# Reworked prologue: transpose order, shared-weight split and replication, engine warm-up, and the interleave of the last tiles

A Trainium2 kernel in raw Bass, reviewed for correctness before it was run.

## The reference

~~~python
import numpy as np
import jax
import jax.numpy as jnp
def _softmax(x, axis=-1):
    return jax.nn.softmax(x, axis=axis)
def _gelu(x):
    return jax.nn.gelu(x, approximate=True)
def _silu(x):
    return jax.nn.silu(x)
def _sigmoid(x):
    return jax.nn.sigmoid(x)
def _layernorm(x, axis=-1, eps=1e-05):
    m = jnp.mean(x, axis=axis, keepdims=True)
    v = jnp.var(x, axis=axis, keepdims=True)
    return (x - m) / jnp.sqrt(v + eps)
def _scatter_add(tgt, idx, src, axis=0):
    return tgt.at[idx].add(src)
def _segment_sum(src, seg, n):
    return jax.ops.segment_sum(src, seg, n)
kernel_name = 'mk_cond_resid_d1_seqx_r4_2056f0'
def setup_inputs(seed: int=0):
    np.random.seed(seed)
    _w = jnp.asarray
    def _rec_inputs():
        import jax
        import jax.numpy as jnp
        _rk = jax.random.key(seed)
        x = -0.000125 + 0.9999 * jax.random.normal(jax.random.fold_in(_rk, 1), (32, 256, 256), jnp.float32)
        _lenS = 256 - jax.random.randint(jax.random.fold_in(_rk, 7), (32,), 0, max(1, 256 // 4) + 1, jnp.int32)
        _lenS2 = 256 - jax.random.randint(jax.random.fold_in(_rk, 8), (32,), 0, max(1, 256 // 4) + 1, jnp.int32)
        itok_B_0_15 = jax.random.randint(jax.random.fold_in(_rk, 11), (32,), 0, 16, jnp.int32)
        return (x, itok_B_0_15)
    x, itok_B_0_15 = _rec_inputs()
    def _L0_cond_setup():
        import jax, jax.numpy as jnp
        import numpy as np
        B, N, DIM = (32, 256, 256)
        HID = 1024
        PART = 64
        OUT = 256
        SHARED = OUT - PART
        E = 16
        key = jax.random.key(seed)
        ks = jax.random.split(key, 8)
        s = 0.02
        return {'x': jax.random.normal(ks[0], (B, N, DIM), dtype=jnp.float32), 'indices': jax.random.randint(ks[1], (B,), 0, E, dtype=jnp.int64), 'fc1_w': jax.random.normal(ks[2], (HID, DIM), dtype=jnp.float32) * s, 'fc1_b': jnp.zeros((HID,), dtype=jnp.float32), 'fc2_w': jax.random.normal(ks[3], (SHARED, HID), dtype=jnp.float32) * s, 'fc2_b': jnp.zeros((SHARED,), dtype=jnp.float32), 'experts_w': jax.random.normal(ks[4], (E, PART, HID), dtype=jnp.float32) * s, 'experts_b': jnp.zeros((E, PART), dtype=jnp.float32)}
    _L0_cond_all = _L0_cond_setup()
    _L0_cond_in = {k: v for k, v in _L0_cond_all.items() if k in ('fc1_w', 'fc1_b', 'fc2_w', 'fc2_b', 'experts_w', 'experts_b')}
    del _L0_cond_all
    return {'x': x, 'itok_B_0_15': itok_B_0_15, 'L0_cond_fc1_w': _L0_cond_in['fc1_w'], 'L0_cond_fc1_b': _L0_cond_in['fc1_b'], 'L0_cond_fc2_w': _L0_cond_in['fc2_w'], 'L0_cond_fc2_b': _L0_cond_in['fc2_b'], 'L0_cond_experts_w': _L0_cond_in['experts_w'], 'L0_cond_experts_b': _L0_cond_in['experts_b']}
def reference(x, itok_B_0_15, L0_cond_fc1_w, L0_cond_fc1_b, L0_cond_fc2_w, L0_cond_fc2_b, L0_cond_experts_w, L0_cond_experts_b):
    import jax
    import jax.numpy as jnp
    def _L0_cond_ref(x, indices, fc1_w, fc1_b, fc2_w, fc2_b, experts_w, experts_b):
        import jax, jax.numpy as jnp
        import numpy as np
        B, N, DIM = (32, 256, 256)
        HID = 1024
        PART = 64
        OUT = 256
        SHARED = OUT - PART
        E = 16
        h = jax.nn.gelu(jnp.einsum('bnd,hd->bnh', x, fc1_w) + fc1_b, approximate=False)
        shared = jnp.einsum('bnh,sh->bns', h, fc2_w) + fc2_b
        We = experts_w[indices]
        be = experts_b[indices]
        expert_x = jnp.einsum('bnh,bph->bnp', h, We) + be[:, None, :]
        return jnp.concatenate([shared, expert_x], axis=-1)
    x = x + _L0_cond_ref(x, itok_B_0_15, L0_cond_fc1_w, L0_cond_fc1_b, L0_cond_fc2_w, L0_cond_fc2_b, L0_cond_experts_w, L0_cond_experts_b)
    return x
_drawn_inputs = setup_inputs
def setup_inputs(seed=0):
    import zlib
    import numpy as np
    out = dict(_drawn_inputs(seed))
    spreads = {'L0_cond_fc1_b': (0.0, 0.1), 'L0_cond_fc2_b': (0.0, 0.1), 'L0_cond_experts_b': (0.0, 0.1)}
    factors = {}
    for name, (base, spread) in spreads.items():
        noise = np.random.default_rng([zlib.crc32(name.encode()), seed]).standard_normal(out[name].shape)
        drawn = base * np.exp(spread * noise) if base else spread * noise
        out[name] = jnp.asarray(drawn.astype(out[name].dtype))
    for name, factor in factors.items():
        out[name] = (out[name] * factor).astype(out[name].dtype)
    return out
~~~

## The kernel before

This version passed the check below.

~~~python
from contextlib import ExitStack
import concourse.bass as bass
from concourse import mybir
FP32 = mybir.dt.float32
FP32R = mybir.dt.float32r
ALU = mybir.AluOpType
ACT = mybir.ActivationFunctionType
HI, LO = 0, 1
def cond_mlp_residual(nc, x, index, fc1_w, fc1_b, fc2_w, fc2_b, experts_w, experts_b, out):
    P = 128
    ROWS, SEQ, DIM = x.shape
    HID = fc1_w.shape[0]
    SHARED = fc2_w.shape[0]
    E, PART = experts_w.shape[0], experts_w.shape[1]
    OUT = SHARED + PART
    B = 2
    T = SEQ // P
    TILES = B * T
    TOK = TILES * P
    BLOCKS = ROWS // B
    D = DIM // P
    K = HID // P
    HALF = K // 2
    BANK = 512
    FC1_BANKS = 4
    x_blocks = x.rearrange("(n b) (p t) d -> n p b (t d)", b=B, t=T)
    out_blocks = out.rearrange("(n b) (p t) d -> n p b (t d)", b=B, t=T)
    ctx = ExitStack()
    with ctx:
        def sbuf(name, shape, dtype=FP32):
            return ctx.enter_context(nc.sbuf_tensor(name, shape, dtype))
        def psum(name, shape):
            return ctx.enter_context(nc.psum_tensor(name, shape, FP32))
        def sem(name):
            return ctx.enter_context(nc.semaphore(name))
        w1t = sbuf("w1t", [P, D, 2, HID], FP32R)
        w2t = sbuf("w2t", [P, 2, B, K, 2 * OUT], FP32R)
        xt = sbuf("xt", [P, 2, D, 2, TOK], FP32R)
        ht = sbuf("ht", [P, 2, 2, K, TOK], FP32R)
        gelu = sbuf("gelu", [P, 2, 2 * TOK])
        x_in = sbuf("x_in", [P, 2, B, T * DIM])
        resid = sbuf("resid", [P, 2, B, T * DIM])
        e_in = sbuf("e_in", [P, 2, HID])
        w2_in = sbuf("w2_in", [P, 2, HID])
        bias = sbuf("bias", [P, 2, B, OUT])
        ident = sbuf("ident", [P, P])
        b1_in = sbuf("b1_in", [K, P])
        b1 = sbuf("b1", [P, K])
        index_sb = sbuf("index_sb", [1, ROWS], mybir.dt.int32)
        w1_in = resid[:, :, :, :].rearrange("p a b (t d) -> p (a b t) d", d=DIM)
        fc1_ps = psum("fc1_ps", [P, FC1_BANKS, BANK])
        acc_ps = psum("acc_ps", [P, 2, BANK])
        tr_ps = psum("tr_ps", [P, 2, BANK])
        w1_loaded = [sem(f"w1_loaded{n}") for n in range(2)]
        w2_loaded = sem("w2_loaded")
        b1_loaded = sem("b1_loaded")
        b2_loaded = sem("b2_loaded")
        index_loaded = sem("index_loaded")
        x_loaded = [sem(f"x_loaded{n}") for n in range(2)]
        e_loaded = [sem(f"e_loaded{n}") for n in range(2)]
        be_loaded = [sem(f"be_loaded{n}") for n in range(2)]
        stored = [sem(f"stored{n}") for n in range(2)]
        ident_zeroed = sem("ident_zeroed")
        ident_ready = sem("ident_ready")
        tr_filled = sem("tr_filled")
        tr_hi = sem("tr_hi")
        tr_lo = sem("tr_lo")
        acc_filled = sem("acc_filled")
        acc_hi = sem("acc_hi")
        acc_drained = sem("acc_drained")
        fc1_filled = sem("fc1_filled")
        gelu_done = sem("gelu_done")
        h_hi = sem("h_hi")
        h_lo = sem("h_lo")
        w2_copied = sem("w2_copied")
        resid_ready = sem("resid_ready")
        cross_added = sem("cross_added")
        TR_W1 = {(0, 0): 0, (0, 1): 1, (1, 0): 4, (1, 1): 5}
        TR_X0, TR_E0, TR_X1, TR_FIRST = 2, 6, 8, 10
        ACC_FIRST = 1 + K // 2
        PAIRS = (BLOCKS - 4) // 2
        block = ctx.enter_context(nc.Block())
        @block.sync
        def _(sp):
            def expert_numbers(row):
                return [sp.value_load(index_sb[0:1, bass.ds(row + b, 1)], min_val=0, max_val=E - 1)
                        for b in range(B)]
            def load_experts(par, experts):
                for b, e in enumerate(experts):
                    sp.dma_start(e_in[b * PART:(b + 1) * PART, par, :],
                                 experts_w[bass.ds(e, 1), :, :].rearrange("o p h -> (o p) h"))\
                        .then_inc(e_loaded[par], 16)
                    sp.dma_start(bias[:, par, b, SHARED:OUT],
                                 experts_b[bass.ds(e, 1), :].to_broadcast([P, PART]))\
                        .then_inc(be_loaded[par], 16)
            def load_x(i, par):
                sp.dma_start(x_in[:, par, :, :], x_blocks[i]).then_inc(x_loaded[par], 16)
            def step(i, par, x_ahead=True, e_ahead=True):
                nxt = 1 - par
                if e_ahead:
                    experts = expert_numbers(B * (i + 2))
                    sp.wait_ge(tr_filled, TR_FIRST + 4 * i - 2)
                    load_experts(par, experts)
                if x_ahead:
                    sp.wait_ge(tr_filled, TR_FIRST + 4 * i)
                    sp.wait_ge(resid_ready, i + 2)
                    load_x(i + 3, nxt)
                for b in range(B):
                    sp.wait_ge(acc_drained, ACC_FIRST + TILES * i + T * (b + 1))
                    sp.dma_start(out_blocks[i][:, b, :], resid[:, par, b, :])\
                        .then_inc(stored[par], 16)
            w1_v = fc1_w.rearrange("(c p) d -> p c d", p=P)
            sp.dma_start(w1_in[:, 0:HALF, :], w1_v[:, 0:HALF, :]).then_inc(w1_loaded[0], 16)
            sp.dma_start(w1_in[:, HALF:K, :], w1_v[:, HALF:K, :]).then_inc(w1_loaded[1], 16)
            sp.dma_start(w2_in[:, 0, :], fc2_w[0:P, :]).then_inc(w2_loaded, 16)
            sp.dma_start(w2_in[0:SHARED - P, 1, :], fc2_w[P:SHARED, :]).then_inc(w2_loaded, 16)
            sp.wait_ge(index_loaded, 16)
            load_experts(0, expert_numbers(0))
            load_x(1, 1)
            load_experts(1, expert_numbers(B))
            sp.wait_ge(tr_filled, TR_X0 + 2)
            sp.wait_ge(resid_ready, 1)
            load_x(2, 0)
            step(0, 0)
            with sp.Fori(0, PAIRS) as m:
                step(2 * m + 1, 1)
                step(2 * m + 2, 0)
            step(BLOCKS - 3, 1, x_ahead=False)
            step(BLOCKS - 2, 0, x_ahead=False, e_ahead=False)
            step(BLOCKS - 1, 1, x_ahead=False, e_ahead=False)
            for par in range(2):
                sp.wait_ge(stored[par], 16 * B * BLOCKS // 2)
        @block.gpsimd
        def _(pool):
            def residual(i, par, use):
                pool.wait_ge(x_loaded[par], 16 * (use + 1))
                pool.wait_ge(be_loaded[par], 16 * B * (use + 1))
                pool.wait_ge(stored[par], 16 * B * use)
                nc.gpsimd.tensor_tensor(
                    resid[:, par, :, :].rearrange("p b (t d) -> p b t d", t=T),
                    x_in[:, par, :, :].rearrange("p b (t d) -> p b t d", t=T),
                    bias[:, par, :, :].unsqueeze(2).to_broadcast([P, B, T, OUT]),
                    ALU.add).then_inc(resid_ready, 1)
            nc.gpsimd.memset(ident[:, :], 0.0).then_inc(ident_zeroed, 1)
            pool.wait_ge(ident_zeroed, 1)
            nc.gpsimd.affine_select(out=ident[:, :], in_=ident[:, :], compare_op=ALU.not_equal,
                                    fill=1.0, base=0, pattern=[[-1, P]], channel_multiplier=1)\
                .then_inc(ident_ready, 1)
            pool.wait_ge(tr_filled, TR_W1[1, 1] + 1)
            pool.wait_ge(b2_loaded, 16 * 2 * B)
            residual(0, 0, 0)
            pool.wait_ge(acc_drained, ACC_FIRST)
            for par, b in ((0, 1), (1, 0), (1, 1)):
                for part in (HI, LO):
                    cols = slice(part * OUT, part * OUT + SHARED)
                    nc.gpsimd.tensor_copy(w2t[:, par, b, :, cols],
                                          w2t[:, 0, 0, :, cols].bitcast(FP32))\
                        .then_inc(w2_copied, 1)
            residual(1, 1, 0)
            with pool.Fori(0, PAIRS) as m:
                residual(2 * m + 2, 0, m + 1)
                residual(2 * m + 3, 1, m + 1)
            residual(BLOCKS - 2, 0, BLOCKS // 2 - 1)
            residual(BLOCKS - 1, 1, BLOCKS // 2 - 1)
        @block.scalar
        def _(act):
            def transposed_hi(dst, src, n):
                act.wait_ge(tr_filled, n + 1)
                nc.scalar.activation(dst, src, ACT.Copy).then_inc(tr_hi, 1)
            def experts_hi(par, n, half, bank):
                transposed_hi(
                    w2t[:, par, :, half * HALF:(half + 1) * HALF, SHARED:OUT],
                    tr_ps[:, bank, :].rearrange("p (k b c) -> p b k c", k=HALF, b=B), n)
            def x_hi(par, n, d, bank):
                transposed_hi(xt[:, par, d, HI, :], tr_ps[:, bank, :], n)
            def w1_hi(half, d):
                n = TR_W1[half, d]
                transposed_hi(w1t[:, d, HI, half * HALF * P:(half + 1) * HALF * P],
                              tr_ps[:, n % 2, :], n)
            def shared_hi(f):
                act.wait_ge(acc_filled, f + 1)
                k = 2 * (f - 1)
                nc.scalar.activation(
                    w2t[:, 0, 0, k:k + 2, 0:SHARED],
                    acc_ps[:, f % 2, :].rearrange("p (k c) -> p k c", k=2)[:, :, 0:SHARED],
                    ACT.Copy).then_inc(acc_hi, 1)
            def chunk(i, par, j):
                n = K * i + j
                r = j // 2
                act.wait_ge(fc1_filled, n + 1)
                if j % 2 == 0 and not (isinstance(i, int) and i == 0 and r < 2):
                    act.wait_ge(h_lo, HALF * i + r - 1)
                half = slice((j % 2) * TOK, (j % 2 + 1) * TOK)
                nc.scalar.activation(gelu[:, r % 2, half], fc1_ps[:, j % FC1_BANKS, :],
                                     ACT.Gelu, bias=b1[:, j:j + 1]).then_inc(gelu_done, 1)
                if j % 2 == 1:
                    act.wait_ge(gelu_done, n + 1)
                    nc.scalar.activation(
                        ht[:, par, HI, 2 * r:2 * r + 2, :].rearrange("p k t -> p (k t)"),
                        gelu[:, r % 2, :], ACT.Copy).then_inc(h_hi, 1)
            def step(i, par, x_ahead=True):
                first = TR_FIRST + 4 * i
                for j in range(K):
                    if j in (0, 2):
                        experts_hi(1 - par, first + j // 2, j // 2, j // 2)
                    if j in (4, 6) and x_ahead:
                        x_hi(par, first + j // 2, j // 2 - 2, j // 2 - 2)
                    chunk(i + 1, 1 - par, j)
            act.dma_start(index_sb[:, :], index.rearrange("(o n) -> o n", o=1))\
                .then_inc(index_loaded, 16)
            act.dma_start(x_in[:, 0, :, :], x_blocks[0]).then_inc(x_loaded[0], 16)
            act.dma_start(b1_in[:, :], fc1_b.rearrange("(k p) -> k p", p=P))\
                .then_inc(b1_loaded, 16)
            for par in range(2):
                for b in range(B):
                    act.dma_start(bias[:, par, b, 0:SHARED],
                                  fc2_b.rearrange("(o n) -> o n", o=1).to_broadcast([P, SHARED]))\
                        .then_inc(b2_loaded, 16)
            w1_hi(0, 0)
            w1_hi(0, 1)
            for d in range(D):
                x_hi(0, TR_X0 + d, d, d)
            act.wait_ge(acc_drained, 1)
            for j in range(K):
                if j == 1:
                    w1_hi(1, 0)
                    w1_hi(1, 1)
                if j in (3, 4, 5, 6):
                    shared_hi(j - 2)
                if j == 6:
                    experts_hi(0, TR_E0, 0, 0)
                if j == 7:
                    experts_hi(0, TR_E0 + 1, 1, 1)
                chunk(0, 0, j)
            for d in range(D):
                x_hi(1, TR_X1 + d, d, d)
            step(0, 0)
            with act.Fori(0, PAIRS) as m:
                step(2 * m + 1, 1)
                step(2 * m + 2, 0)
            step(BLOCKS - 3, 1)
            step(BLOCKS - 2, 0, x_ahead=False)
        @block.vector
        def _(dve):
            def transposed_lo(dst, src, hi, n):
                dve.wait_ge(tr_hi, n + 1)
                nc.vector.tensor_tensor(dst, src, hi.bitcast(FP32), ALU.subtract)\
                    .then_inc(tr_lo, 1)
            def experts_lo(par, n, half, bank):
                ks = slice(half * HALF, (half + 1) * HALF)
                transposed_lo(
                    w2t[:, par, :, ks, OUT + SHARED:2 * OUT],
                    tr_ps[:, bank, :].rearrange("p (k b c) -> p b k c", k=HALF, b=B),
                    w2t[:, par, :, ks, SHARED:OUT], n)
            def x_lo(par, n, d, bank):
                transposed_lo(xt[:, par, d, LO, :], tr_ps[:, bank, :], xt[:, par, d, HI, :], n)
            def w1_lo(half, d):
                n = TR_W1[half, d]
                cols = slice(half * HALF * P, (half + 1) * HALF * P)
                transposed_lo(w1t[:, d, LO, cols], tr_ps[:, n % 2, :], w1t[:, d, HI, cols], n)
            def shared_lo(f):
                dve.wait_ge(acc_hi, f)
                k = 2 * (f - 1)
                nc.vector.tensor_tensor(
                    w2t[:, 0, 0, k:k + 2, OUT:OUT + SHARED],
                    acc_ps[:, f % 2, :].rearrange("p (k c) -> p k c", k=2)[:, :, 0:SHARED],
                    w2t[:, 0, 0, k:k + 2, 0:SHARED].bitcast(FP32), ALU.subtract)\
                    .then_inc(acc_drained, 1)
            def pair_lo(i, par, r):
                dve.wait_ge(h_hi, HALF * i + r + 1)
                nc.vector.tensor_tensor(
                    ht[:, par, LO, 2 * r:2 * r + 2, :].rearrange("p k t -> p (k t)"),
                    gelu[:, r % 2, :],
                    ht[:, par, HI, 2 * r:2 * r + 2, :].rearrange("p k t -> p (k t)").bitcast(FP32),
                    ALU.subtract).then_inc(h_lo, 1)
            def tile_out(i, par, t):
                q = TILES * i + t
                bank = (ACC_FIRST + t) % 2
                dst = resid[:, par, t // T, (t % T) * DIM:(t % T + 1) * DIM]
                dve.wait_ge(acc_filled, ACC_FIRST + q + 1)
                if t == 0:
                    dve.wait_ge(resid_ready, i + 1)
                nc.vector.tensor_tensor(dst, acc_ps[:, bank, OUT:2 * OUT], dst, ALU.add)\
                    .then_inc(cross_added, 1)
                dve.wait_ge(cross_added, q + 1)
                nc.vector.tensor_tensor(dst, acc_ps[:, bank, 0:OUT], dst, ALU.add)\
                    .then_inc(acc_drained, 1)
            def step(i, par, x_ahead=True):
                first = TR_FIRST + 4 * i
                for j in range(K):
                    if j in (0, 2):
                        experts_lo(1 - par, first + j // 2, j // 2, j // 2)
                    if j in (4, 6) and x_ahead:
                        x_lo(par, first + j // 2, j // 2 - 2, j // 2 - 2)
                    if j % 2 == 1:
                        pair_lo(i + 1, 1 - par, j // 2)
                        tile_out(i, par, j // 2)
            w1_lo(0, 0)
            w1_lo(0, 1)
            for d in range(D):
                x_lo(0, TR_X0 + d, d, d)
            dve.wait_ge(acc_filled, 1)
            nc.vector.tensor_copy(b1[:, :], acc_ps[:, 0, 0:K]).then_inc(acc_drained, 1)
            for j in range(K):
                if j == 1:
                    w1_lo(1, 0)
                    w1_lo(1, 1)
                if j in (3, 4, 5, 6):
                    shared_lo(j - 2)
                if j == 6:
                    experts_lo(0, TR_E0, 0, 0)
                if j == 7:
                    experts_lo(0, TR_E0 + 1, 1, 1)
                if j % 2 == 1:
                    pair_lo(0, 0, j // 2)
            for d in range(D):
                x_lo(1, TR_X1 + d, d, d)
            step(0, 0)
            with dve.Fori(0, PAIRS) as m:
                step(2 * m + 1, 1)
                step(2 * m + 2, 0)
            step(BLOCKS - 3, 1)
            step(BLOCKS - 2, 0, x_ahead=False)
            for t in range(TILES):
                tile_out(BLOCKS - 1, 1, t)
        @block.tensor
        def _(pe):
            def transpose_bank(n, bank, pieces):
                if not (isinstance(n, int) and n < 2):
                    pe.wait_ge(tr_lo, n - 1)
                for c, piece in enumerate(pieces):
                    last = nc.tensor.transpose(tr_ps[:, bank, c * P:(c + 1) * P], piece,
                                               ident[:, :])
                last.then_inc(tr_filled, 1)
            def w1_bank(half, d):
                n = TR_W1[half, d]
                pe.wait_ge(w1_loaded[half], 16)
                transpose_bank(n, n % 2, [w1_in[:, c, d * P:(d + 1) * P]
                                          for c in range(half * HALF, (half + 1) * HALF)])
            def x_bank(par, use, n, d, bank):
                if d == 0:
                    pe.wait_ge(x_loaded[par], 16 * (use + 1))
                transpose_bank(n, bank, [
                    x_in[:, par, t // T, (t % T) * DIM + d * P:(t % T) * DIM + (d + 1) * P]
                    for t in range(TILES)])
            def experts_bank(par, use, n, half, bank):
                if half == 0:
                    pe.wait_ge(e_loaded[par], 16 * B * (use + 1))
                transpose_bank(n, bank, [e_in[:, par, k * P:(k + 1) * P]
                                         for k in range(half * HALF, (half + 1) * HALF)])
            def shared_bank(f):
                if f == 1:
                    pe.wait_ge(w2_loaded, 32)
                else:
                    pe.wait_ge(acc_drained, f - 1)
                for c in range(2):
                    k = 2 * (f - 1) + c
                    ks = slice(k * P, (k + 1) * P)
                    at = c * (BANK // 2)
                    nc.tensor.transpose(acc_ps[:, f % 2, at:at + P], w2_in[:, 0, ks], ident[:, :])
                    last = nc.tensor.transpose(acc_ps[:, f % 2, at + P:at + SHARED],
                                               w2_in[0:SHARED - P, 1, ks],
                                               ident[0:SHARED - P, 0:SHARED - P])
                last.then_inc(acc_filled, 1)
            def stage2_chunk(i, par, j):
                n = K * i + j
                if not (isinstance(i, int) and i == 0 and j < FC1_BANKS):
                    pe.wait_ge(gelu_done, n - FC1_BANKS + 1)
                js = slice(j * P, (j + 1) * P)
                terms = [(d, w, v) for d in range(D) for w, v in ((HI, HI), (HI, LO), (LO, HI))]
                for at, (d, w, v) in enumerate(terms):
                    last = nc.tensor.matmul(fc1_ps[:, j % FC1_BANKS, :], w1t[:, d, w, js],
                                            xt[:, par, d, v, :],
                                            start=(at == 0), stop=(at == len(terms) - 1))
                last.then_inc(fc1_filled, 1)
            def stage3_half(i, par, t, half):
                q = TILES * i + t
                bank = (ACC_FIRST + t) % 2
                if half == 0:
                    pe.wait_ge(acc_drained, ACC_FIRST + q - 1)
                if t == 0:
                    pe.wait_ge(h_lo, HALF * i + (half + 1) * HALF // 2)
                ts = slice(t * P, (t + 1) * P)
                for k in range(half * HALF, (half + 1) * HALF):
                    nc.tensor.matmul(acc_ps[:, bank, :], ht[:, par, HI, k, ts],
                                     w2t[:, par, t // T, k, :], start=(k == 0), stop=False)
                    last = nc.tensor.matmul(acc_ps[:, bank, OUT:2 * OUT], ht[:, par, LO, k, ts],
                                            w2t[:, par, t // T, k, 0:OUT],
                                            start=False, stop=(k == K - 1))
                if half == 1:
                    last.then_inc(acc_filled, 1)
            def step(i, par, e_use, x_use, x_ahead=True):
                first = TR_FIRST + 4 * i
                for j in range(K):
                    if j in (0, 2):
                        experts_bank(1 - par, e_use, first + j // 2, j // 2, j // 2)
                    if j in (4, 6) and x_ahead:
                        x_bank(par, x_use, first + j // 2, j // 2 - 2, j // 2 - 2)
                    if j == 0:
                        pe.wait_ge(tr_lo, first)
                    stage2_chunk(i + 1, 1 - par, j)
                    stage3_half(i, par, j // 2, j % 2)
            pe.wait_ge(ident_ready, 1)
            pe.wait_ge(b1_loaded, 16)
            nc.tensor.transpose(acc_ps[:, 0, 0:K], b1_in[:, :], ident[0:K, 0:K])\
                .then_inc(acc_filled, 1)
            w1_bank(0, 0)
            w1_bank(0, 1)
            for d in range(D):
                x_bank(0, 0, TR_X0 + d, d, d)
            pe.wait_ge(tr_lo, TR_X0 + D)
            for j in range(K):
                if j == 1:
                    w1_bank(1, 0)
                    w1_bank(1, 1)
                if j in (3, 4, 5, 6):
                    shared_bank(j - 2)
                if j == 4:
                    pe.wait_ge(tr_lo, TR_W1[1, 1] + 1)
                if j in (6, 7):
                    experts_bank(0, 0, TR_E0 + j - 6, j - 6, j - 6)
                stage2_chunk(0, 0, j)
            for d in range(D):
                x_bank(1, 0, TR_X1 + d, d, d)
            pe.wait_ge(w2_copied, 6)
            step(0, 0, 0, 1)
            with pe.Fori(0, PAIRS) as m:
                step(2 * m + 1, 1, m + 1, m + 1)
                step(2 * m + 2, 0, m + 1, m + 2)
            step(BLOCKS - 3, 1, BLOCKS // 2 - 1, BLOCKS // 2 - 1)
            step(BLOCKS - 2, 0, BLOCKS // 2 - 1, 0, x_ahead=False)
            for t in range(TILES):
                for half in range(2):
                    stage3_half(BLOCKS - 1, 1, t, half)
_INS = ["x", "itok_B_0_15", "L0_cond_fc1_w", "L0_cond_fc1_b", "L0_cond_fc2_w", "L0_cond_fc2_b",
        "L0_cond_experts_w", "L0_cond_experts_b"]
def kernel(**inputs):
    import numpy as np
    import concourse.bacc as bacc
    from concourse.bass_utils import run_bass_kernel_spmd
    nc = bacc.Bacc("TRN2", target_bir_lowering=False, num_devices=1)
    arrays, args = {}, []
    for name in _INS:
        a = np.ascontiguousarray(inputs[name])
        arrays[f"in_{name}"] = a
        args.append(nc.dram_tensor(f"in_{name}", a.shape, mybir.dt.from_np(a.dtype),
                                   kind="ExternalInput").ap())
    out = nc.dram_tensor("out", arrays["in_x"].shape, FP32, kind="ExternalOutput").ap()
    cond_mlp_residual(nc, *args, out)
    r = run_bass_kernel_spmd(nc, [arrays], core_ids=[0])
    return r.results[0]["out"]
~~~

## The change

The change shortens the start-up and the tail of the two-row pipelined MLP. The first x block is transposed ahead of the fc1 weights, block 1's x transposes move into the first fc1 loop, and block 0's expert transposes move after it. The shared fc2 split moves wholly to the Vector engine. Its replication moves from GpSimd to two Vector copies and four SP-queue DMAs, and the PE waits for each copy only where it is first read. Dummy matmuls and a dummy Gelu warm the PE clock and load the activation table early, and the last block interleaves two tiles per half.

~~~diff
--- before.py
+++ after.py
@@ -22,8 +22,9 @@
     K = HID // P
     HALF = K // 2
     BANK = 512
     FC1_BANKS = 4
+    WARM = 8
     x_blocks = x.rearrange("(n b) (p t) d -> n p b (t d)", b=B, t=T)
     out_blocks = out.rearrange("(n b) (p t) d -> n p b (t d)", b=B, t=T)
     ctx = ExitStack()
     with ctx:
@@ -65,19 +66,21 @@
         tr_filled = sem("tr_filled")
         tr_hi = sem("tr_hi")
         tr_lo = sem("tr_lo")
         acc_filled = sem("acc_filled")
-        acc_hi = sem("acc_hi")
+        shared_hi = sem("shared_hi")
         acc_drained = sem("acc_drained")
         fc1_filled = sem("fc1_filled")
         gelu_done = sem("gelu_done")
         h_hi = sem("h_hi")
         h_lo = sem("h_lo")
-        w2_copied = sem("w2_copied")
+        row_copied = sem("row_copied")
+        odd_copied = sem("odd_copied")
+        gelu_loaded = sem("gelu_loaded")
         resid_ready = sem("resid_ready")
         cross_added = sem("cross_added")
-        TR_W1 = {(0, 0): 0, (0, 1): 1, (1, 0): 4, (1, 1): 5}
-        TR_X0, TR_E0, TR_X1, TR_FIRST = 2, 6, 8, 10
+        TR_X0, TR_X1, TR_E0, TR_FIRST = 0, 6, 8, 10
+        TR_W1 = {(0, 0): 2, (0, 1): 3, (1, 0): 4, (1, 1): 5}
         ACC_FIRST = 1 + K // 2
         PAIRS = (BLOCKS - 4) // 2
         block = ctx.enter_context(nc.Block())
         @block.sync
@@ -109,16 +112,23 @@
                     sp.wait_ge(acc_drained, ACC_FIRST + TILES * i + T * (b + 1))
                     sp.dma_start(out_blocks[i][:, b, :], resid[:, par, b, :])\
                         .then_inc(stored[par], 16)
             w1_v = fc1_w.rearrange("(c p) d -> p c d", p=P)
+            sp.dma_start(x_in[:, 0, :, :], x_blocks[0]).then_inc(x_loaded[0], 16)
             sp.dma_start(w1_in[:, 0:HALF, :], w1_v[:, 0:HALF, :]).then_inc(w1_loaded[0], 16)
             sp.dma_start(w1_in[:, HALF:K, :], w1_v[:, HALF:K, :]).then_inc(w1_loaded[1], 16)
             sp.dma_start(w2_in[:, 0, :], fc2_w[0:P, :]).then_inc(w2_loaded, 16)
             sp.dma_start(w2_in[0:SHARED - P, 1, :], fc2_w[P:SHARED, :]).then_inc(w2_loaded, 16)
             sp.wait_ge(index_loaded, 16)
+            load_x(1, 1)
             load_experts(0, expert_numbers(0))
-            load_x(1, 1)
             load_experts(1, expert_numbers(B))
+            sp.wait_ge(acc_drained, ACC_FIRST)
+            for b in range(B):
+                for cols in (slice(0, SHARED), slice(OUT, OUT + SHARED)):
+                    sp.dma_start(w2t[:, 1, b, :, cols].bitcast(FP32),
+                                 w2t[:, 0, 0, :, cols].bitcast(FP32))\
+                        .then_inc(odd_copied, 16)
             sp.wait_ge(tr_filled, TR_X0 + 2)
             sp.wait_ge(resid_ready, 1)
             load_x(2, 0)
             step(0, 0)
@@ -148,15 +158,8 @@
                 .then_inc(ident_ready, 1)
             pool.wait_ge(tr_filled, TR_W1[1, 1] + 1)
             pool.wait_ge(b2_loaded, 16 * 2 * B)
             residual(0, 0, 0)
-            pool.wait_ge(acc_drained, ACC_FIRST)
-            for par, b in ((0, 1), (1, 0), (1, 1)):
-                for part in (HI, LO):
-                    cols = slice(part * OUT, part * OUT + SHARED)
-                    nc.gpsimd.tensor_copy(w2t[:, par, b, :, cols],
-                                          w2t[:, 0, 0, :, cols].bitcast(FP32))\
-                        .then_inc(w2_copied, 1)
             residual(1, 1, 0)
             with pool.Fori(0, PAIRS) as m:
                 residual(2 * m + 2, 0, m + 1)
                 residual(2 * m + 3, 1, m + 1)
@@ -176,15 +179,8 @@
             def w1_hi(half, d):
                 n = TR_W1[half, d]
                 transposed_hi(w1t[:, d, HI, half * HALF * P:(half + 1) * HALF * P],
                               tr_ps[:, n % 2, :], n)
-            def shared_hi(f):
-                act.wait_ge(acc_filled, f + 1)
-                k = 2 * (f - 1)
-                nc.scalar.activation(
-                    w2t[:, 0, 0, k:k + 2, 0:SHARED],
-                    acc_ps[:, f % 2, :].rearrange("p (k c) -> p k c", k=2)[:, :, 0:SHARED],
-                    ACT.Copy).then_inc(acc_hi, 1)
             def chunk(i, par, j):
                 n = K * i + j
                 r = j // 2
                 act.wait_ge(fc1_filled, n + 1)
@@ -205,36 +201,34 @@
                         experts_hi(1 - par, first + j // 2, j // 2, j // 2)
                     if j in (4, 6) and x_ahead:
                         x_hi(par, first + j // 2, j // 2 - 2, j // 2 - 2)
                     chunk(i + 1, 1 - par, j)
+            act.dma_start(b1_in[:, :], fc1_b.rearrange("(k p) -> k p", p=P))\
+                .then_inc(b1_loaded, 16)
             act.dma_start(index_sb[:, :], index.rearrange("(o n) -> o n", o=1))\
                 .then_inc(index_loaded, 16)
-            act.dma_start(x_in[:, 0, :, :], x_blocks[0]).then_inc(x_loaded[0], 16)
-            act.dma_start(b1_in[:, :], fc1_b.rearrange("(k p) -> k p", p=P))\
-                .then_inc(b1_loaded, 16)
             for par in range(2):
                 for b in range(B):
                     act.dma_start(bias[:, par, b, 0:SHARED],
                                   fc2_b.rearrange("(o n) -> o n", o=1).to_broadcast([P, SHARED]))\
                         .then_inc(b2_loaded, 16)
+            act.wait_ge(ident_ready, 1)
+            nc.scalar.activation(gelu[:, 0, 0:1], ident[:, 0:1], ACT.Gelu).then_inc(gelu_loaded, 1)
+            act.wait_ge(gelu_loaded, 1)
+            for d in range(D):
+                x_hi(0, TR_X0 + d, d, d)
             w1_hi(0, 0)
             w1_hi(0, 1)
-            for d in range(D):
-                x_hi(0, TR_X0 + d, d, d)
+            w1_hi(1, 0)
             act.wait_ge(acc_drained, 1)
             for j in range(K):
                 if j == 1:
-                    w1_hi(1, 0)
                     w1_hi(1, 1)
-                if j in (3, 4, 5, 6):
-                    shared_hi(j - 2)
-                if j == 6:
-                    experts_hi(0, TR_E0, 0, 0)
-                if j == 7:
-                    experts_hi(0, TR_E0 + 1, 1, 1)
+                if j in (6, 7):
+                    x_hi(1, TR_X1 + j - 6, j - 6, j - 6)
                 chunk(0, 0, j)
-            for d in range(D):
-                x_hi(1, TR_X1 + d, d, d)
+            for half in range(2):
+                experts_hi(0, TR_E0 + half, half, half)
             step(0, 0)
             with act.Fori(0, PAIRS) as m:
                 step(2 * m + 1, 1)
                 step(2 * m + 2, 0)
@@ -257,16 +251,17 @@
             def w1_lo(half, d):
                 n = TR_W1[half, d]
                 cols = slice(half * HALF * P, (half + 1) * HALF * P)
                 transposed_lo(w1t[:, d, LO, cols], tr_ps[:, n % 2, :], w1t[:, d, HI, cols], n)
-            def shared_lo(f):
-                dve.wait_ge(acc_hi, f)
+            def shared_split(f):
                 k = 2 * (f - 1)
-                nc.vector.tensor_tensor(
-                    w2t[:, 0, 0, k:k + 2, OUT:OUT + SHARED],
-                    acc_ps[:, f % 2, :].rearrange("p (k c) -> p k c", k=2)[:, :, 0:SHARED],
-                    w2t[:, 0, 0, k:k + 2, 0:SHARED].bitcast(FP32), ALU.subtract)\
-                    .then_inc(acc_drained, 1)
+                src = acc_ps[:, f % 2, :].rearrange("p (k c) -> p k c", k=2)[:, :, 0:SHARED]
+                hi = w2t[:, 0, 0, k:k + 2, 0:SHARED]
+                dve.wait_ge(acc_filled, f + 1)
+                nc.vector.tensor_copy(hi, src).then_inc(shared_hi, 1)
+                dve.wait_ge(shared_hi, f)
+                nc.vector.tensor_tensor(w2t[:, 0, 0, k:k + 2, OUT:OUT + SHARED], src,
+                                        hi.bitcast(FP32), ALU.subtract).then_inc(acc_drained, 1)
             def pair_lo(i, par, r):
                 dve.wait_ge(h_hi, HALF * i + r + 1)
                 nc.vector.tensor_tensor(
                     ht[:, par, LO, 2 * r:2 * r + 2, :].rearrange("p k t -> p (k t)"),
@@ -294,28 +289,30 @@
                         x_lo(par, first + j // 2, j // 2 - 2, j // 2 - 2)
                     if j % 2 == 1:
                         pair_lo(i + 1, 1 - par, j // 2)
                         tile_out(i, par, j // 2)
+            dve.wait_ge(acc_filled, 1)
+            nc.vector.tensor_copy(b1[:, :], acc_ps[:, 0, 0:K]).then_inc(acc_drained, 1)
+            for d in range(D):
+                x_lo(0, TR_X0 + d, d, d)
             w1_lo(0, 0)
             w1_lo(0, 1)
-            for d in range(D):
-                x_lo(0, TR_X0 + d, d, d)
-            dve.wait_ge(acc_filled, 1)
-            nc.vector.tensor_copy(b1[:, :], acc_ps[:, 0, 0:K]).then_inc(acc_drained, 1)
+            w1_lo(1, 0)
             for j in range(K):
                 if j == 1:
-                    w1_lo(1, 0)
                     w1_lo(1, 1)
+                if j in (6, 7):
+                    x_lo(1, TR_X1 + j - 6, j - 6, j - 6)
                 if j in (3, 4, 5, 6):
-                    shared_lo(j - 2)
-                if j == 6:
-                    experts_lo(0, TR_E0, 0, 0)
-                if j == 7:
-                    experts_lo(0, TR_E0 + 1, 1, 1)
+                    shared_split(j - 2)
                 if j % 2 == 1:
                     pair_lo(0, 0, j // 2)
-            for d in range(D):
-                x_lo(1, TR_X1 + d, d, d)
+            for half in range(2):
+                experts_lo(0, TR_E0 + half, half, half)
+            dve.wait_ge(acc_drained, ACC_FIRST)
+            for cols in (slice(0, SHARED), slice(OUT, OUT + SHARED)):
+                nc.vector.tensor_copy(w2t[:, 0, 1, :, cols], w2t[:, 0, 0, :, cols].bitcast(FP32))\
+                    .then_inc(row_copied, 1)
             step(0, 0)
             with dve.Fori(0, PAIRS) as m:
                 step(2 * m + 1, 1)
                 step(2 * m + 2, 0)
@@ -396,43 +393,51 @@
                         experts_bank(1 - par, e_use, first + j // 2, j // 2, j // 2)
                     if j in (4, 6) and x_ahead:
                         x_bank(par, x_use, first + j // 2, j // 2 - 2, j // 2 - 2)
                     if j == 0:
-                        pe.wait_ge(tr_lo, first)
+                        pe.wait_ge(tr_lo, TR_X1 + D if isinstance(i, int) and i == 0 else first)
                     stage2_chunk(i + 1, 1 - par, j)
+                    if isinstance(i, int) and i == 0 and j == 0:
+                        pe.wait_ge(tr_lo, TR_E0 + 2)
+                    if isinstance(i, int) and i == 0 and j == 2 * T:
+                        pe.wait_ge(row_copied, 2)
                     stage3_half(i, par, j // 2, j % 2)
             pe.wait_ge(ident_ready, 1)
+            for _ in range(WARM):
+                nc.tensor.matmul(fc1_ps[:, FC1_BANKS - 1, 0:P], ident[:, :], ident[:, :],
+                                 start=True, stop=True)
             pe.wait_ge(b1_loaded, 16)
             nc.tensor.transpose(acc_ps[:, 0, 0:K], b1_in[:, :], ident[0:K, 0:K])\
                 .then_inc(acc_filled, 1)
+            for d in range(D):
+                x_bank(0, 0, TR_X0 + d, d, d)
             w1_bank(0, 0)
             w1_bank(0, 1)
-            for d in range(D):
-                x_bank(0, 0, TR_X0 + d, d, d)
-            pe.wait_ge(tr_lo, TR_X0 + D)
+            w1_bank(1, 0)
+            pe.wait_ge(tr_lo, TR_W1[0, 1] + 1)
             for j in range(K):
                 if j == 1:
-                    w1_bank(1, 0)
                     w1_bank(1, 1)
                 if j in (3, 4, 5, 6):
                     shared_bank(j - 2)
                 if j == 4:
                     pe.wait_ge(tr_lo, TR_W1[1, 1] + 1)
                 if j in (6, 7):
-                    experts_bank(0, 0, TR_E0 + j - 6, j - 6, j - 6)
+                    x_bank(1, 0, TR_X1 + j - 6, j - 6, j - 6)
                 stage2_chunk(0, 0, j)
-            for d in range(D):
-                x_bank(1, 0, TR_X1 + d, d, d)
-            pe.wait_ge(w2_copied, 6)
+            for half in range(2):
+                experts_bank(0, 0, TR_E0 + half, half, half)
             step(0, 0, 0, 1)
+            pe.wait_ge(odd_copied, 16 * 2 * B)
             with pe.Fori(0, PAIRS) as m:
                 step(2 * m + 1, 1, m + 1, m + 1)
                 step(2 * m + 2, 0, m + 1, m + 2)
             step(BLOCKS - 3, 1, BLOCKS // 2 - 1, BLOCKS // 2 - 1)
             step(BLOCKS - 2, 0, BLOCKS // 2 - 1, 0, x_ahead=False)
-            for t in range(TILES):
+            for t in range(0, TILES, 2):
                 for half in range(2):
-                    stage3_half(BLOCKS - 1, 1, t, half)
+                    for u in range(2):
+                        stage3_half(BLOCKS - 1, 1, t + u, half)
 _INS = ["x", "itok_B_0_15", "L0_cond_fc1_w", "L0_cond_fc1_b", "L0_cond_fc2_w", "L0_cond_fc2_b",
         "L0_cond_experts_w", "L0_cond_experts_b"]
 def kernel(**inputs):
     import numpy as np
~~~

## The check

The check is the build for the chip, then a run in the instruction-level simulator with its race detector on. The run must end, and the outputs must be finite and agree with the reference within bounds. The ways it can end:

A. it passes
B. a data race: two accesses to the same memory (SBUF, PSUM or DRAM) that nothing orders, a PSUM bank conflict among them
C. a semaphore race: a wait that different increments can meet, or an increment or clear that is not ordered with a wait and can change what the wait sees
D. deadlock or hang: instructions wait on each other for ever, whether the build finds the cycle, the simulator stops, or the run times out
E. NaN or inf turns up in an output or on the way
F. wrong values: finite, but they differ from the reference by more than the check allows
G. a read of memory that was never written or still holds another tile's data, or an access out of bounds
H. the build refuses the kernel: no space, an operand or instruction that the hardware rules do not allow, or a check of the builder such as low-precision accumulation
I. the chip stops the program with an error

## The review, before the run

**Least trusted: the reload of `e_in[:, 0]` in SP's `step(0, 0)`.** The transpose numbers are now X0 = 0,1; W1 = 2..5; X1 = 6,7; E0 = 8,9; the steady state starts at 10. SP guards the expert reload with `sp.wait_ge(tr_filled, TR_FIRST + 4 * i - 2)`.

- For i ≥ 1 this is right. Block i's experts are transposes 4i+6 and 4i+7, and the threshold is 4i+8.
- For i = 0 the threshold is 8. That fitted when `TR_E0` was 6, because a count of 8 meant E0 had been read.
- Now a count of 8 only shows that X1 has been transposed. E0 needs 10.

After that wait, `load_experts(0, experts)` writes block 2's expert weights into `e_in[:, 0, :]`. The PE still has to run `stage2_chunk(0, 0, 7)` and then read the same bytes in `experts_bank(0, 0, TR_E0 + half, half, half)`.

SP's earlier waits do not help:
- `acc_drained >= 5` comes from `shared_split(4)`, at j = 6.
- `tr_filled >= 2` and `resid_ready >= 1` concern x block 0.

None of them follows the E0 transposes. The DMA may well land after the reads in simulated time, since SP first issues four large copies and an x load. The values could then be right, but nothing orders the PE read with the DMA write.

The same gap touches `e_loaded[0]`. The PE's first wait for 32 is no longer ordered before the reload's increments to 64, so a semaphore complaint is possible too. The data write precedes those increments.

**Other reuse guards under the new numbering**
- `load_x(2, 0)` waits for `tr_filled >= 2` and `resid_ready >= 1`; X0 is now 0,1. Safe.
- `load_x(3, 1)` waits for 10 and `resid_ready >= 2`; X1 is 6,7. Safe.
- `load_experts(0, ...)` also rewrites bias columns. Their reader, residual(0), is covered by `resid_ready >= 1`.
- `resid` aliases `w1_in`. Pool waits for `tr_filled >= 6`, after the last W1 transpose. Safe.

**PSUM**
- tr_ps parity holds for every n, and each refill waits for `tr_lo >= n - 1`.
- acc_ps: f = 2 waits for the b1 drain; f = 3 and f = 4 wait for the drains of f = 1 and f = 2.
- The warm matmuls write fc1 bank 3, which is read only after chunk 3 restarts it on the same engine.
- Tail: q = 60..63 wait for drains 64..67, which are the previous owners of each bank. The two open groups use different banks.

**w2t**
- Row copy: DVE waits for `acc_drained >= 5`, and the PE waits for `row_copied >= 2` at j = 4, where t = 2 first uses b = 1.
- Odd parity: four DMAs give 64, and the PE waits for 64 before step 1. Their columns are disjoint from the expert columns.
- In `stage3_half(0, 0, 0, 1)`, k = 6,7 come from f = 4, while the PE has directly seen only `acc_drained >= 4`. It relies on `tr_lo >= 10` and `h_lo >= 4`, incremented by later DVE instructions. In-order DVE completion makes this sound.
- The DMAs bitcast both sides to FP32, so there is no cast on a hardware queue. The bits were already rounded. A builder check on float32r producers is a small risk.

**Prologue order and deadlock**
- fc1 chunk 0 waits for `tr_lo >= 4` (X0 and W1 half 0); chunk 4 waits for 6.
- At j = 6 the PE fills shared bank 4 before X1. DVE drains X1 before shared bank 4, and the PE blocks on neither. No cycle found.
- SP's new `acc_drained` wait comes after every load that the prologue needs.

**Scalar and numerics**
- The dummy Gelu reads `ident` after `ident_ready`, and its write to `gelu` is followed by a wait on `gelu_loaded`.
- `shared_split` waits for `shared_hi` before reading `hi` back. The hi/lo arithmetic is unchanged.

Chances: A 7%, B 73%, C 11%, D 1%, E 0.5%, F 2%, G 1%, H 4%, I 0.5%.

Forecast: B.

## The result

The version failed with a data race.

~~~text
RaceCondition: Single-core race (core 0)
WRITE(e_in) without proper synchronization with prior op READ(e_in) which is PE instruction #106, but this WRITE is only synchronized with PE instructions through #99. The current op is SDMA packets on HWDGE queue of SP (qSPDynamicHW) engines 0,1,2,3,4,5,6,7,8,9,10,11,12,13,14,15 (#19 on engine 0).
Prior Instruction I-1229 :  PE Matmult wait:S[tr_lo]>=7 out=[dt.float32@tr_ps_set:[[1024, 128], [1, 128]]] in=[dt.float32@ident_set:[[128, 128], [1, 128]], dt.float32@e_in_set:[[2048, 128], [1, 128]]] start_tensor_calc=True stop_tensor_calc=True is_transpose=True tile_size=(128, 128) tile_position=(0, 0) 
Current Instruction I-166 :  SP DMACopy out=[dt.float32@e_in_set:[[2048, 64], [1, 1024]], R64[SP_bcreg0_lo:SP_bcreg0_hi]] in=[dt.float32@in_L0_cond_experts_w_set:R[SP_tmp_164][[1024, 64], [1, 1024]], R64[SP_bcreg0_lo:SP_bcreg0_hi]] queue=qSPDynamicHW mode=Copy oob_is_err=True cce_op=AluOpType.bypass single_packet=False ant_dge_precooked=False  update:S[e_loaded0]+=16
~~~

## The repair

A later version passed the same check. Against the failing version:

~~~diff
--- before.py
+++ after.py
@@ -102,7 +102,8 @@
                 nxt = 1 - par
                 if e_ahead:
                     experts = expert_numbers(B * (i + 2))
-                    sp.wait_ge(tr_filled, TR_FIRST + 4 * i - 2)
+                    sp.wait_ge(tr_filled, TR_E0 + 2 if isinstance(i, int) and i == 0
+                               else TR_FIRST + 4 * i - 2)
                     load_experts(par, experts)
                 if x_ahead:
                     sp.wait_ge(tr_filled, TR_FIRST + 4 * i)
~~~

## Why

**The fault.** The change renumbers the prologue transposes and, in doing so, swaps X1 and E0: `TR_X0, TR_X1, TR_E0, TR_FIRST = 0, 6, 8, 10`. Before it, E0 was 6 and X1 was 8. The PE prologue follows suit: X1 is transposed inside the fc1 loop at j = 6 and 7, and `experts_bank(0, 0, TR_E0 + half, half, half)` runs after the loop as transposes 8 and 9.

SP's `step` still guards the reload of `e_in[:, par]` with `sp.wait_ge(tr_filled, TR_FIRST + 4 * i - 2)`.
- For i ≥ 1, block i's experts are transposes 4i+6 and 4i+7, and the threshold 4i+8 covers both.
- For i = 0 the threshold is 8. With E0 at 6 and 7 that was also right. With E0 at 8 and 9, a count of 8 only shows that X1 is done.

**The tool's numbers.** Counting PE matmuls and transposes from one in code order:

| Point | Running count |
|---|---|
| 8 warm matmuls, 1 for b1 | 9 |
| X0 (8) and three W1 banks (12) | 29 |
| j = 0 | 35 |
| j = 1, with `w1_bank(1, 1)` | 45 |
| j = 2 | 51 |
| j = 3, 4, 5, each with a shared bank | 61, 71, 81 |
| j = 6, shared bank, X1 bank and chunk | 95 |
| j = 7, the second X1 bank | 99 |
| six matmuls of chunk 7 | 105 |
| first transpose of E0 | 106 |

So #99 is the transpose that raises `tr_filled` to 8, which is exactly where SP's wait stops. #106 is the first read of `e_in[:, 0]`. Its printed wait, `S[tr_lo]>=7`, is n − 1 for n = 8.

The writer updates `S[e_loaded0]` with 64 rows of 1024, so it is an expert copy for parity 0. SP issues 19 DMAs before the first expert copy of `step(0, 0)`. The printed "#19 on engine 0" fits that copy if DMAs are numbered from zero, a base the message does not state. The prologue's own parity-0 copies come far earlier in the queue.

SP's earlier waits add nothing. `acc_drained` reaches `ACC_FIRST` through shared bank 4, filled at j = 6. `resid_ready >= 1` rests on `tr_filled >= 6`. Both lie before #99.

**The repair.** For i = 0 SP now waits for `TR_E0 + 2`, which is 10. The last transpose of E0's second half makes that increment, so both halves have been read before block 2's experts are written. This is a cure: the missing order now exists in a semaphore. The else branch keeps the old expression for every other i, where it was already right.

It adds no cycle. Block 0's and block 1's experts and x block 2 are issued before this wait, and the later version passed. SP's next wait in the same step, for `load_x(3, 1)`, already asked for 10.

The repair touches no other line. The warm-up matmuls, the early Gelu, `shared_split`, the `odd_copied` and `row_copied` copies and the tail interleave all stand unchanged in the passing version.

**Not settled.** Nothing shows whether the failing version's outputs would have been wrong, since the run stopped at the race. Nor is it shown whether the unordered increments of `e_loaded[0]` would have drawn a complaint of their own.

## On a chip

The hazard is real on a chip: nothing in the code holds the DMA back until the PE has read `e_in[:, 0]`, and the Trainium skill's architecture overview calls unsynchronised concurrent access to the same memory a real hazard. If the copy landed first, block 0 would silently use block 2's expert weights in whole or in part. Whether DMA latency would always lose to six matmuls and the E0 transposes is not run.

## The review in hindsight

The review was right in cause, place and letter. The deciding step was to list the new transpose numbers and test the unchanged wait at i = 0 separately from i ≥ 1: "Now a count of 8 only shows that X1 has been transposed. E0 needs 10."

It then named what still lay between the wait and the read, `stage2_chunk(0, 0, 7)`. That is the gap between #99 and #106 in the message. It also checked that SP's `acc_drained`, `tr_filled >= 2` and `resid_ready` waits do not close the gap, so the suspicion was not dropped on the strength of an incidental wait.

Its 11% on a semaphore race over `e_loaded[0]` was a fair second reading of the same missing order; the tool reported the data race. The places it cleared, such as the tail's drains and the `row_copied` and `odd_copied` waits, remain as they were in the version that passed.

## What to carry to other kernels

When a prologue is reordered around a shared counting semaphore, recompute every threshold on every engine that waits on it, including lines the change does not touch. A steady-state formula such as `TR_FIRST + 4 * i - 2` may hold at i = 0 only because the prologue used to imitate the loop's order, so check the first trip on its own. For each reload of a buffer, name each engine's last read of the old contents and confirm that the awaited counts include those reads' increments.
